# A change to a kernel

A Trainium2 kernel in raw Bass. Each change is traced through the code before it is run; then its result is given, and at the end why.

## The inputs

The reference program's inputs, by name, type and shape:

~~~text
L0_attn_x: float32 [1, 2048, 128]
L0_attn_kernel: float32 [3, 16, 128, 64]
L0_attn_WO: float32 [1, 1024, 128]
L0_ffn_W1: float32 [512, 128]
L0_ffn_b1: float32 [512]
L0_ffn_W2: float32 [128, 512]
L0_ffn_b2: float32 [128]
L1_attn_qkv_w: float32 [3072, 128]
L1_attn_out_w: float32 [128, 1024]
L1_attn_bias_p: float32 [16, 1, 1]
L1_attn_bias_a: float32 [16, 1, 1]
L1_attn_rope_freqs: float32 [32]
L1_ffn_Wr: float32 [128, 8]
L1_ffn_br: float32 [8]
L1_ffn_ln_g: float32 [128]
L1_ffn_ln_b: float32 [128]
L1_ffn_W1: float32 [8, 128, 512]
L1_ffn_b1: float32 [8, 512]
L1_ffn_W2: float32 [8, 512, 128]
L1_ffn_b2: float32 [8, 128]
~~~

## The kernel

This version passes the check below. Parts that the changes do not touch are left out, as marked.

~~~python
import concourse.bass as bass
from concourse import mybir
from contextlib import ExitStack
F32 = mybir.dt.float32
F16 = mybir.dt.float16
BF16 = mybir.dt.bfloat16
ALU = mybir.AluOpType
ACT = mybir.ActivationFunctionType
AX = mybir.AxisListType
P = 128
D = 128
S = 2048
H = 16
DH = 64
NT = S // P
QC = 512
NC = S // QC
NCH = H * NC
NS = NT // 2
# ... lines 20 to 25 stand in the diff
RING = 6
LAG = 2
ROUND = 12582912.0
LINE = 2 * S
SEGS = P // H
# ... lines 31 to 35 left out
class Memory:
    def __init__(self, nc, ctx):
        self.nc, self.ctx = nc, ctx
    def sb(self, name, shape, dt=F32):
        return self.ctx.enter_context(self.nc.sbuf_tensor(name, shape, dt))
    def ps(self, name, shape, dt=F32):
        return self.ctx.enter_context(self.nc.psum_tensor(name, shape, dt))
    def sem(self, name):
        return self.ctx.enter_context(self.nc.semaphore(name))
def flat(ap):
    return ap.rearrange("p a b -> p (a b)")
def constants_stage(nc, k, x):
    with ExitStack() as ctx:
        m = Memory(nc, ctx)
        zeroed, made, loaded = m.sem("c_zeroed"), m.sem("c_made"), m.sem("c_loaded")
        block = ctx.enter_context(nc.Block())
        @block.sync
        def _(sp):
            sp.dma_start(k.x[:, :, :], x.rearrange("a (t p) m -> p (a t) m", p=P)).then_inc(loaded, 16)
            sp.wait_ge(loaded, 16)
        @block.gpsimd
        def _(pool):
            nc.gpsimd.memset(k.ident[:, :], 0.0).then_inc(zeroed, 1)
            nc.gpsimd.memset(k.ones[:, :], 1.0)
            pool.wait_ge(zeroed, 1)
            nc.gpsimd.affine_select(out=k.ident[:, :], in_=k.ident[:, :], compare_op=ALU.not_equal, fill=1.0,
                                    base=0, pattern=[[-1, P]], channel_multiplier=1).then_inc(made, 1)
            pool.wait_ge(made, 1)
            nc.gpsimd.tensor_copy(k.ident16[:, :], k.ident[:, :])
def layernorm_stage(nc, k, tag, src, dst, dstT, affine=None):
    with ExitStack() as ctx:
        m = Memory(nc, ctx)
        stats, mv = m.sb(tag + "stats", [P, NT, 6]), m.sb(tag + "mv", [P, NT, 2])
        std, rstd = m.sb(tag + "std", [P, NT]), m.sb(tag + "rstd", [P, NT])
        tp = m.ps(tag + "tp", [P, 4, 4, P])
        stats_done, mv_done, var_done = m.sem(tag + "stats_done"), m.sem(tag + "mv_done"), m.sem(tag + "var_done")
        std_done, rstd_done, tile_done = m.sem(tag + "std_done"), m.sem(tag + "rstd_done"), m.sem(tag + "tile_done")
        turned, copied, scaled = m.sem(tag + "turned"), m.sem(tag + "copied"), m.sem(tag + "scaled")
        block = ctx.enter_context(nc.Block())
        @block.vector
        def _(ve):
# ... lines 77 to 88 left out
            for t in range(NT):
# ... lines 90 to 93 left out
                else:
                    gain, shift, _ = affine
# ... lines 96 to 101 left out
        def _(pe):
            for t in range(NT):
                pe.wait_ge(tile_done, t + 1)
                nc.tensor.transpose(tp[:, t // 4, t % 4, :], dst[:, t, :], k.ident[:, :]).then_inc(turned, 1)
        @block.scalar
        def _(act):
            act.wait_ge(var_done, 1)
            nc.scalar.activation(std[:, :], std[:, :], ACT.Sqrt).then_inc(std_done, 1)
            for g in range(4):
                act.wait_ge(turned, 4 * g + 4)
                nc.scalar.activation(dstT[:, 4 * g * P:4 * (g + 1) * P], flat(tp[:, g, :, :]), ACT.Copy)\
                   .then_inc(copied, 1)
def ternary_ffn_stage(nc, k, t_in, gate, w0, w0_loaded):
    with ExitStack() as ctx:
        m = Memory(nc, ctx)
        W1, b1, W2, b2 = (t_in["L0_ffn_" + name] for name in ("W1", "b1", "W2", "b2"))
        Wqkv, Wo = t_in["L1_attn_qkv_w"], t_in["L1_attn_out_w"]
        NW = 3 * H * DH // P
        NG = (NW + H) // 4
        w = m.sb("tf_w", [P, 2, FF])
        mag = m.sb("tf_mag", [P, 2, FF])
        part, scale = m.sb("tf_part", [P, 2]), m.sb("tf_scale", [P, 2])
# ... lines 124 to 127 left out
        room = flat(k.va[:, :, :])
        hT = room[:, 0:FT * S].rearrange("p (j s) -> p j s", j=FT)
        raw = room[:, FT * S:FT * S + NW * D].rearrange("p (t m) -> p t m", m=D)
        out2 = room[:, FT * S + NW * D:FT * S + NW * D + 2 * H * DH].rearrange("p (h a d) -> p h a d", h=H, a=2)
        pos = k.room[:, 2 * S:3 * S].bitcast(mybir.dt.int32)
        ang, turns = flat(k.acc[:, :, :]), flat(gate[:, :, :])
        freq = m.sb("tf_freq", [P, 1])
        hi, lo = m.sb("tf_hi", [P, 6]), m.sb("tf_lo", [P, 6])
# ... lines 136 to 147 stand in the diff
        block = ctx.enter_context(nc.Block())
        @block.sync
        def _(sp):
            sp.dma_start(w[:, 0, :].rearrange("p (j m) -> p j m", m=D),
                         W1.rearrange("(j p) m -> p j m", p=P)).then_inc(loaded, 16)
            sp.dma_start(w[:, 1, :], W2).then_inc(loaded, 16)
            sp.dma_start(bias1[:, :], b1.rearrange("(j p) -> p j", p=P),
                         allow_slow_non_contiguous=True).then_inc(loaded, 16)
            sp.dma_start(bias2[:, :], b2.rearrange("(a d) -> a d", a=1)).then_inc(loaded, 16)
            for q in range(P // 32):
                sp.dma_start(freq[32 * q:32 * q + 32, :], t_in["L1_attn_rope_freqs"].rearrange("(d a) -> d a", a=1),
                             allow_slow_non_contiguous=True).then_inc(freq_loaded, 16)
            for dst, src in ((k.slope, t_in["L1_attn_bias_p"]), (k.rate, t_in["L1_attn_bias_a"])):
                sp.dma_start(dst[:, :], bass.AP(src.tensor, src.offset, [[1, H], [0, P // H], [1, 1]]),
                             allow_slow_non_contiguous=True).then_inc(slopes_loaded, 16)
# ... lines 163 to 170 stand in the diff
        @block.scalar
        def _(act):
            act.wait_ge(loaded, 64)
            for i in range(2):
                nc.scalar.activation(mag[:, i, :], w[:, i, :], ACT.Abs).then_inc(mags, 1)
            for i in range(2):
                act.wait_ge(turned, i + 1)
                nc.scalar.activation(wT[:, i, :], ps[:, 1 + i, :], ACT.Copy).then_inc(copied, 1)
            for j in range(FT):
                for c in range(NC):
                    n = NC * j + c
                    act.wait_ge(up, n + 1)
                    nc.scalar.activation(hT[:, j, c * QC:(c + 1) * QC], ps[:, n % 4, :], ACT.Gelu,
                                         bias=bias1[:, j:j + 1]).then_inc(act_done, 1)
# ... lines 185 to 189 left out
            for g in range(NG):
                act.wait_ge(w_turned, g + 1)
                n = 4 * g
                if n < NW:
                    i, at = n // 8, (n % 8) * P
                    dst = k.w1[:, i, at:at + 4 * P]
                else:
                    dst = flat(k.wo1[:, n - NW:n - NW + 4, :])
                nc.scalar.activation(dst, ps[:, g % 4, :], ACT.Copy).then_inc(w_copied, 1)
# ... lines 199 to 205 left out
        def _(ve):
            done = 0
            def link(ins):
                nonlocal done
                done += 1
                ins.then_inc(chain, 1)
                ve.wait_ge(chain, done)
# ... lines 213 to 256 left out
        def _(pe):
# ... lines 258 to 284 left out
            for q in range(NT):
# ... lines 286 to 289 left out
                last = nc.tensor.matmul(o, k.ones[0:1, 0:P], bias2[:, :], start=False, stop=True)
# ... lines 291 to 297 left out
def start_weight_loads(nc, k, w, W, Wo, loaded):
    with nc.Block() as block:
        @block.sync
        def _(sp):
            for i in range(3):
                sp.dma_start(w[:, i, :].rearrange("p (h d) -> p h d", h=H),
                             W[i].rearrange("h m d -> m h d")).then_inc(loaded, 16)
            for half in range(2):
                sp.dma_start(k.wo[half * DH:(half + 1) * DH, :, :],
                             Wo[0].rearrange("(d h) m -> d h m", h=H)).then_inc(loaded, 16)
# ... lines 308 to 310 left out
def qkv_stage(nc, k, layer, w, rope=None):
    rotate = rope is not None
    with ExitStack() as ctx:
# ... lines 314 to 319 left out
        NB = 4
        ps = m.ps(g + "ps", [P, NB, 1024])
        oh, ol = m.sb(g + "oh", [P, 2, S], F16), m.sb(g + "ol", [P, 2, S], F16)
        t1 = m.sb(g + "t1", [P, 3, 1024]) if rotate else None
        t2 = m.sb(g + "t2", [P, 3, 1024]) if rotate else None
        chain, turned, peaked = m.sem(g + "chain"), m.sem(g + "turned"), m.sem(g + "peaked")
        job, high, low, stored = m.sem(g + "job"), m.sem(g + "high"), m.sem(g + "low"), [m.sem(g + "stored0"), m.sem(g + "stored1")]
# ... lines 327 to 332 stand in the diff
        @block.sync
        def _(sp):
            if layer == 0:
                sp.wait_ge(line_done, 1)
                sp.dma_start(k.bias_line.rearrange("h (s i) -> (h s) i", i=SEG), k.line[:, :]).then_inc(line_stored, 16)
            for n in range(2 * (H // 2)):
                pr, i = divmod(n, 2)
                sp.wait_ge(high, NV + 2 * n + 2)
                sp.wait_ge(low, NV + 2 * n + 2)
                sp.dma_start(k.qk_high[i, pr], oh[:, n % 2, :]).then_inc(stored[n % 2], 16)
                sp.dma_start(k.qk_low[i, pr], ol[:, n % 2, :]).then_inc(stored[n % 2], 16)
            for b in range(2):
                sp.wait_ge(stored[b], 32 * (H // 2))
            if layer == 0:
                sp.wait_ge(line_stored, 16)
        @block.vector
        def _(ve):
            done = 0
            def link(ins):
                nonlocal done
                done += 1
                ins.then_inc(chain, 1)
                ve.wait_ge(chain, done)
            if layer == 0:
                ve.wait_ge(turned, 1)
                link(nc.vector.reduce_max(peak[:, :], ps[0:6, 0, 0:P], AX.X))
                link(nc.vector.tensor_scalar(peak[:, :], peak[:, :], PEAK_MIN, None, ALU.max))
                nc.vector.tensor_scalar(diag[:, :], k.ident[0:6, 0:6], peak[:, 0:1], None, ALU.mult).then_inc(scaled, 1)
# ... lines 361 to 387 left out
            for j, (pr, i, half) in enumerate(pairs):
# ... lines 389 to 408 left out
                nc.vector.tensor_tensor(ol[:, b, sl], ps[:, n % NB, :], oh[:, b, sl], ALU.subtract).then_inc(low, 1)
# ... lines 410 to 416 left out
        def _(act):
            for n in range(NV):
                act.wait_ge(job, n + 1)
                nc.scalar.activation(k.va[:, n, 0:512], ps[:, n % NB, 0:512], ACT.Copy).then_inc(high, 1)
            for j, (pr, i, half) in enumerate(pairs):
# ... lines 422 to 425 left out
                if rotate:
                    act.wait_ge(rot, j + 1)
                    src = t1[:, j % 3, :]
                else:
# ... lines 430 to 438 stand in the diff
                    nc.gpsimd.tensor_tensor(t1[:, j % 3, :], t1[:, j % 3, :], t2[:, j % 3, :], ALU.add)\
                      .then_inc(rot, 1)
            else:
                pool.wait_ge(sloped, 1)
                nc.gpsimd.tensor_scalar(k.line[:, :], k.line[:, :], k.slope[:, 0:1], None, ALU.mult).then_inc(line_done, 1)
        @block.tensor
        def _(pe):
            if layer == 0:
                nc.tensor.transpose(ps[0:6, 0, 0:P], k.amax[:, :], k.ident[:, :]).then_inc(turned, 1)
                pe.wait_ge(scaled, 1)
                nc.tensor.matmul(ps[:, 1, 0:6], k.ones[0:6, 0:P], diag[:, :], start=True, stop=True).then_inc(peaked, 1)
                pe.wait_ge(wready, 1)
            for n in range(NV):
# ... lines 452 to 454 left out
                for c in range(2):
                    last = nc.tensor.matmul(ps[:, n % NB, c * 512:(c + 1) * 512], k.xnT[:, n * P:(n + 1) * P],
                                            w[:, 2, c * 512:(c + 1) * 512], start=True, stop=True)
                last.then_inc(job, 1)
            pe.wait_ge(wready, 2 if rotate else 3)
            for j, (pr, i, half) in enumerate(pairs):
                if rotate:
# ... lines 462 to 466 left out
                    for c in range(2):
                        q0 = half * 1024 + c * 512
                        for u, mat in enumerate((w, wsw)):
                            last = nc.tensor.matmul(ps[:, 2 * (j % 2) + u, c * 512:(c + 1) * 512],
# ... lines 471 to 482 left out
def attention_stage(nc, k, layer, bias=False):
    with ExitStack() as ctx:
# ... lines 485 to 495 left out
        prob = k.room[:, :].rearrange("p (r w) -> p r w", r=RING)
# ... lines 497 to 503 left out
        ones_set, loaded = m.sem(g + "ones_set"), m.sem(g + "loaded")
# ... lines 505 to 507 left out
        st_ready, exp_done, added = m.sem(g + "st_ready"), m.sem(g + "exp_done"), m.sem(g + "added")
# ... lines 509 to 514 left out
        block = ctx.enter_context(nc.Block())
# ... lines 516 to 519 left out
        def _(sp):
            for h in range(H):
                if h >= 1:
                    sp.wait_ge(loaded, 16 * loads * h)
                if h >= 2:
                    sp.wait_ge(st_read, NS * NC * (h - 1))
                at = slice((h % 2) * S, (h % 2 + 1) * S)
                pr, half = h // 2, slice((h % 2) * DH, (h % 2 + 1) * DH)
                for low in (slice(0, DH), slice(DH, P)):
                    sp.dma_start(qh[low, at], k.qk_high[0, pr][half, :]).then_inc(loaded, 16)
                    sp.dma_start(kh[low, at], k.qk_high[1, pr][half, :]).then_inc(loaded, 16)
                    sp.dma_start(ql[low, at], k.qk_low[0, pr][half, :]).then_inc(loaded, 16)
                    sp.dma_start(kl[low, at], k.qk_low[1, pr][half, :]).then_inc(loaded, 16)
                if bias:
                    sp.dma_start(tab[:, h % 2, :], k.bias_rows(h)).then_inc(loaded, 16)
# ... lines 535 to 743 left out
        def _(pool):
# ... lines 745 to 750 left out
            for n in range(NCH):
# ... lines 752 to 754 left out
                for s in range(1, pool_adds + 1):
                    step = NS * n + s
                    pool.wait_ge(exp_done, step + 1)
                    first = prob[:, (step - 1) % RING, :] if s == 1 else t
                    if s >= 2:
                        pool.wait_ge(summed, pool_adds * n + s - 1)
                    nc.gpsimd.tensor_tensor(t, first, prob[:, step % RING, :], ALU.add).then_inc(summed, 1)
                pool.wait_ge(summed, pool_adds * (n + 1))
                nc.gpsimd.tensor_tensor(t[:, 0:QC], t[:, 0:QC], t[:, QC:2 * QC], ALU.add).then_inc(folded, 1)
def combine_stage(nc, k, layer, gate, out=None):
    with ExitStack() as ctx:
        m = Memory(nc, ctx)
        prod, summed, stored = m.sem(f"m{layer}_prod"), m.sem(f"m{layer}_sum"), m.sem(f"m{layer}_stored")
        block = ctx.enter_context(nc.Block())
        @block.vector
        def _(ve):
            for t in range(NT):
                nc.vector.tensor_tensor(k.acc[:, t, :], k.acc[:, t, :], gate[:, t, :], ALU.mult).then_inc(prod, 1)
            for t in range(NT):
                ve.wait_ge(prod, t + 1)
                nc.vector.tensor_tensor(k.x[:, t, :], k.x[:, t, :], k.acc[:, t, :], ALU.add).then_inc(summed, 1)
        if out is not None:
            @block.sync
            def _(sp):
                o = out.rearrange("a (t p) m -> p (a t) m", p=P)
                for q in range(4):
# ... lines 781 to 843 stand in the diff
            def link(ins):
                nonlocal done
                done += 1
                ins.then_inc(chain, 1)
# ... lines 848 to 979 stand in the diff
    with ExitStack() as ctx:
        m = Memory(nc, ctx)
        k = Shared()
        k.x = m.sb("x", [P, NT, D])
        k.room = m.sb("room", [P, RING * 2 * QC])
        k.xn = k.room[:, 0:NT * D].rearrange("p (t d) -> p t d", d=D)
        k.xnT = k.room[:, NT * D:NT * D + S]
        k.acc = m.sb("acc", [P, NT, D])
        k.gate = m.sb("gate", [P, NT, D])
        k.va = m.sb("va", [P, NT, H * DH])
        k.wo = m.sb("wo", [P, H, D])
# ... lines 991 to 996 stand in the diff
        k.qk_low = nc.dram_tensor("qk_low", (2, H // 2, P, S), F16, kind="Internal").ap()
        k.bias_line = nc.dram_tensor("bias_line", (H, LINE), F32, kind="Internal").ap()
        def bias_rows(h):
            rows = bass.AP(k.bias_line.tensor, 0, [[LINE, H], [1, P], [1, BW]])
            return rows[bass.ds(h, 1)].rearrange("a p w -> (a p) w")
        k.bias_rows = bias_rows
        with (nc.sbuf_tensor("w1", [P, 3, H * DH], F32) as w1, nc.sbuf_tensor("wo1", [P, H, D], F32) as wo1,
              nc.sbuf_tensor("rope", [P, 2, S], F32) as table):
            k.w1, k.wo1, k.table = w1, wo1, table
            with nc.sbuf_tensor("w0", [P, 3, H * DH], F32) as w, nc.semaphore("w0_loaded") as w_loaded:
                constants_stage(nc, k, t["L0_attn_x"])
                start_weight_loads(nc, k, w, t["L0_attn_kernel"], t["L0_attn_WO"], w_loaded)
                layernorm_stage(nc, k, "n0_", k.x, k.xn, k.xnT)
                ternary_ffn_stage(nc, k, t, k.gate, w, w_loaded)
                qkv_stage(nc, k, 0, w)
# ... lines 1012 to 1018 stand in the diff
_INS = ['L0_attn_x', 'L0_attn_kernel', 'L0_attn_WO', 'L0_ffn_W1', 'L0_ffn_b1', 'L0_ffn_W2', 'L0_ffn_b2',
        'L1_attn_qkv_w', 'L1_attn_out_w', 'L1_attn_bias_p', 'L1_attn_bias_a', 'L1_attn_rope_freqs',
        'L1_ffn_Wr', 'L1_ffn_br', 'L1_ffn_ln_g', 'L1_ffn_ln_b', 'L1_ffn_W1', 'L1_ffn_b1', 'L1_ffn_W2', 'L1_ffn_b2']
def kernel(**inputs):
# ... lines 1023 to 1036 left out
~~~

## The check

Each version is built for the chip and then run in the instruction-level simulator with its race detector on. The run must end, and the outputs must be finite and agree with the reference within bounds. A version can fail by a data race, a semaphore race, a deadlock, NaN or inf, wrong values, a read of memory that it has not written, or a refusal by the build. The simulator fills memory that was never written with NaN and refuses most reads of bytes that still belong to an earlier tile. The race detector takes semaphore waits and drains, with what follows from them, as order. Queue order serves between TensorE's matmuls and transposes, except in the row-tile case below; on another engine it does not order a compute instruction's write after an earlier compute instruction's read, whatever the distance. It also counts as data races, when nothing orders them, two engines on one PSUM bank and 32-partition quadrant, reads included; two matmuls from different row tiles of one tiling mode into one bank and quadrant; and two Pool instructions in which different Q7 cores both read or both write the same 16 partitions, the cores being counted from each operand's start partition. A wait on an engine's compute instruction covers its earlier compute instructions. Most reads of SBUF or PSUM bytes last written under another tensor's name are refused, padding included.

## Change 1, to the kernel above

~~~diff
--- before.py
+++ after.py
@@ -20,6 +20,7 @@
 FF = 512
 FT = FF // P
 NE = 8
+TL = NT + NE - 1
 LN_EPS = 1e-05
 PEAK_MIN = 1e-15
 MAXROW = P
@@ -136,12 +137,14 @@
         place, segment = m.sb("tf_place", [P, 1]), m.sb("tf_segment", [P, 1])
         placei = m.sb("tf_placei", [P, 1], mybir.dt.int32)
         linei = m.sb("tf_linei", [P, SEG], mybir.dt.int32)
+        blank = m.sb("tf_blank", [P, D])
         ps = m.ps("tf_ps", [P, 8, 512])
         raw_loaded, out_loaded, freq_loaded, slopes_loaded = (m.sem("tf_raw_loaded"), m.sem("tf_out_loaded"),
                                                               m.sem("tf_freq_loaded"), m.sem("tf_slopes_loaded"))
         positions, reduced, sines, lined, logged = (m.sem("tf_positions"), m.sem("tf_reduced"), m.sem("tf_sines"),
                                                     m.sem("tf_lined"), m.sem("tf_logged"))
         w_turned, w_copied = m.sem("tf_w_turned"), m.sem("tf_w_copied")
+        blanked, cleared = m.sem("tf_blanked"), m.sem("tf_cleared")
         loaded, mags, summed, scaled = m.sem("tf_loaded"), m.sem("tf_mags"), m.sem("tf_summed"), m.sem("tf_scaled")
         chain, turned, copied = m.sem("tf_chain"), m.sem("tf_turned"), m.sem("tf_copied")
         up, act_done, down, gated = m.sem("tf_up"), m.sem("tf_act"), m.sem("tf_down"), m.sem("tf_gated")
@@ -163,8 +166,13 @@
             sp.dma_start(raw[:, :, :], Wqkv.rearrange("(t p) m -> p t m", p=P)).then_inc(raw_loaded, 16)
             for half in range(2):
                 sp.dma_start(out2[:, :, half, :], Wo.rearrange("m (h d) -> m h d", h=H)).then_inc(out_loaded, 16)
+            sp.wait_ge(blanked, 1)
+            sp.dma_start(k.sorted_in.rearrange("(i p) d -> p i d", p=P),
+                         blank[:, :].unsqueeze(1).broadcast_to([P, TL, D])).then_inc(cleared, 16)
+            sp.wait_ge(cleared, 16)
         @block.gpsimd
         def _(pool):
+            nc.gpsimd.memset(blank[:, :], 0.0).then_inc(blanked, 1)
             nc.gpsimd.iota(pos, pattern=[[1, S]], base=0, channel_multiplier=0).then_inc(positions, 1)
             nc.gpsimd.iota(placei[:, :], pattern=[[1, 1]], base=0, channel_multiplier=1).then_inc(positions, 1)
             nc.gpsimd.iota(linei[:, :], pattern=[[1, SEG]], base=-(S - 1), channel_multiplier=0).then_inc(positions, 1)
@@ -327,6 +335,7 @@
         wready, scaled = m.sem(g + "wready"), m.sem(g + "scaled")
         prod, rot = m.sem(g + "prod"), m.sem(g + "rot")
         sloped, line_done, line_stored = m.sem(g + "sloped"), m.sem(g + "line_done"), m.sem(g + "line_stored")
+        gathered = m.sem(g + "gathered") if rotate else None
         NV = NT
         pairs = [(pr, i, half) for pr in range(H // 2) for i in range(2) for half in range(2)]
         block = ctx.enter_context(nc.Block())
@@ -430,9 +439,17 @@
                     act.wait_ge(job, n + 1)
                     src = ps[:, n % NB, :]
                 nc.scalar.activation(oh[:, b, half * 1024:(half + 1) * 1024], src, ACT.Copy).then_inc(high, 1)
+            if rotate:
+                act.wait_ge(gathered, 16 * NT)
+                for q in range(NT):
+                    nc.scalar.activation(k.gate[:, q, :], k.gate[:, q, :], ACT.Silu, scale=k.prob[:, q:q + 1])
         @block.gpsimd
         def _(pool):
             if rotate:
+                for q in range(NT):
+                    nc.gpsimd.indirect_dma_start(k.gate[:, q, :], None, k.sorted_out[:, :],
+                                                 bass.IndirectOffsetOnAxis(ap=k.spot[:, q:q + 1], axis=0))\
+                      .then_inc(gathered, 16)
                 nc.gpsimd.tensor_copy(flat(k.wo[:, :, :]), flat(k.wo1[:, :, :]))
                 for j in range(len(pairs)):
                     pool.wait_ge(prod, 2 * j + 2)
@@ -781,63 +798,82 @@
                     sp.wait_ge(summed, 4 * q + 4)
                     sp.dma_start(o[:, 4 * q:4 * q + 4, :], k.x[:, 4 * q:4 * q + 4, :]).then_inc(stored, 16)
                 sp.wait_ge(stored, 64)
-def experts_stage(nc, k, t):
+def experts_stage(nc, k, t, fetched):
     with ExitStack() as outer:
         mo = Memory(nc, outer)
-        nT = mo.sb("ex_nT", [D, S])
-        onehot = mo.sb("ex_onehot", [P, NT, NE])
-        oneT, oneT16 = mo.sb("ex_oneT", [NE, S]), mo.sb("ex_oneT16", [NE, S], F16)
-        prob = mo.sb("ex_prob", [P, NT])
+        tiles = mo.sb("ex_tiles", [P, TL], mybir.dt.int32)
+        hot = mo.sb("ex_hot", [NE, TL])
         w1 = mo.sb("ex_w1", [D, NE, FF])
-        w2 = flat(k.va[:, :, :])[:, 2 * (NE + FT) * QC:2 * (NE + FT) * QC + FT * NE * D]
-        w2 = w2.rearrange("p (j e d) -> p j e d", j=FT, e=NE)
-        gain, shift = mo.sb("ex_gain", [P, D]), mo.sb("ex_shift", [P, D])
-        affine_loaded, weights_loaded = mo.sem("ex_affine_loaded"), mo.sem("ex_weights_loaded")
-        def start_loads(sp):
+        scattered, weights_loaded = mo.sem("ex_scattered"), mo.sem("ex_weights_loaded")
+        w2 = flat(k.va[:, :, :])[:, 0:FT * NE * D].rearrange("p (j e d) -> p j e d", j=FT, e=NE)
+        route_stage(nc, k, t, tiles, hot, w1, w2, scattered, weights_loaded)
+        expert_tiles_stage(nc, k, t, tiles, hot, w1, w2, scattered, weights_loaded, fetched)
+def route_stage(nc, k, t, tiles, hot, w1, w2, scattered, weights_loaded):
+    with ExitStack() as ctx:
+        m = Memory(nc, ctx)
+        wr, br = m.sb("rt_w", [D, NE]), m.sb("rt_b", [P, NE])
+        gain, shift = m.sb("rt_gain", [P, D]), m.sb("rt_shift", [P, D])
+        stats, mv = m.sb("rt_stats", [P, NT, 6]), m.sb("rt_mv", [P, NT, 2])
+        std, rstd = m.sb("rt_std", [P, NT]), m.sb("rt_rstd", [P, NT])
+        logit, rank = m.sb("rt_logit", [P, NT, NE]), m.sb("rt_rank", [P, NT, NE])
+        ranki = m.sb("rt_ranki", [P, NT, NE], mybir.dt.int32)
+        e, top = m.sb("rt_e", [P, NT, NE]), m.sb("rt_top", [P, NT])
+        onehot = m.sb("rt_onehot", [P, NT, NE])
+        before = m.sb("rt_before", [P, 2, 2 * NT, NE])
+        ends = m.sb("rt_ends", [P, 2, 2 * NE])
+        counti = m.sb("rt_counti", [P, TL], mybir.dt.int32)
+        count, owner = m.sb("rt_count", [P, TL]), m.sb("rt_owner", [P, TL])
+        reached = m.sb("rt_reached", [P, TL, NE])
+        namei, name = m.sb("rt_namei", [NE, 1], mybir.dt.int32), m.sb("rt_name", [NE, 1])
+        spot = m.sb("rt_spot", [P, NT])
+        tri = m.sb("rt_tri", [P, P])
+        ps = m.ps("rt_ps", [P, NT, NE])
+        pos = m.ps("rt_pos", [P, NT, NE])
+        tot = m.ps("rt_tot", [P, NE])
+        loaded, affine_loaded, made, counted, chain = (m.sem("rt_loaded"), m.sem("rt_affine"), m.sem("rt_made"),
+                                                       m.sem("rt_counted"), m.sem("rt_chain"))
+        shifted, exped, added, ranked = m.sem("rt_shifted"), m.sem("rt_exped"), m.sem("rt_added"), m.sem("rt_ranked")
+        stats_done, mv_done, var_done = m.sem("rt_stats_done"), m.sem("rt_mv_done"), m.sem("rt_var_done")
+        std_done, placed, tile_done, scaled = (m.sem("rt_std_done"), m.sem("rt_placed"), m.sem("rt_tile_done"),
+                                               m.sem("rt_scaled"))
+        block = ctx.enter_context(nc.Block())
+        @block.sync
+        def _(sp):
+            sp.dma_start(wr[:, :], t["L1_ffn_Wr"]).then_inc(loaded, 16)
+            sp.dma_start(br[:, :], t["L1_ffn_br"].partition_broadcast(P)).then_inc(loaded, 16)
             sp.dma_start(gain[:, :], t["L1_ffn_ln_g"].partition_broadcast(P)).then_inc(affine_loaded, 16)
             sp.dma_start(shift[:, :], t["L1_ffn_ln_b"].partition_broadcast(P)).then_inc(affine_loaded, 16)
             sp.dma_start(w1[:, :, :], t["L1_ffn_W1"].rearrange("e m f -> m e f")).then_inc(weights_loaded, 16)
             for j in range(FT):
                 sp.dma_start(w2[:, j, :, :], t["L1_ffn_W2"][:, j * P:(j + 1) * P, :].rearrange("e f d -> f e d"))\
                   .then_inc(weights_loaded, 16)
-        router_stage(nc, k, t, onehot, oneT, oneT16, prob, start_loads)
-        layernorm_stage(nc, k, "n2_", k.xn, k.acc, nT, affine=(gain[:, :], shift[:, :], affine_loaded))
-        expert_products_stage(nc, k, t, nT, onehot, oneT, oneT16, prob, w1, w2, weights_loaded)
-def router_stage(nc, k, t, onehot, oneT, oneT16, prob, start_loads):
-    with ExitStack() as ctx:
-        m = Memory(nc, ctx)
-        wr, br = m.sb("rt_w", [D, NE]), m.sb("rt_b", [1, NE])
-        logit, rank = m.sb("rt_logit", [P, NT, NE]), m.sb("rt_rank", [P, NT, NE])
-        ranki = m.sb("rt_ranki", [P, NT, NE], mybir.dt.int32)
-        e, top = m.sb("rt_e", [P, NT, NE]), m.sb("rt_top", [P, NT])
-        ps = m.ps("rt_ps", [P, NT, NE])
-        tp = m.ps("rt_tp", [NE, 4, 512])
-        loaded, made, counted, chain = m.sem("rt_loaded"), m.sem("rt_made"), m.sem("rt_counted"), m.sem("rt_chain")
-        shifted, exped, chosen, turned, copied = (m.sem("rt_shifted"), m.sem("rt_exped"), m.sem("rt_chosen"),
-                                                  m.sem("rt_turned"), m.sem("rt_copied"))
-        block = ctx.enter_context(nc.Block())
-        @block.sync
-        def _(sp):
-            sp.dma_start(wr[:, :], t["L1_ffn_Wr"]).then_inc(loaded, 16)
-            sp.dma_start(br[:, :], t["L1_ffn_br"].rearrange("(a e) -> a e", a=1)).then_inc(loaded, 16)
-            start_loads(sp)
         @block.gpsimd
         def _(pool):
             nc.gpsimd.iota(ranki[:, :, :], pattern=[[0, NT], [-1, NE]], base=NE, channel_multiplier=0)\
               .then_inc(counted, 1)
+            nc.gpsimd.iota(counti[:, :], pattern=[[1, TL]], base=0, channel_multiplier=0).then_inc(counted, 1)
+            nc.gpsimd.iota(namei[:, :], pattern=[[1, 1]], base=0, channel_multiplier=1).then_inc(counted, 1)
+            nc.gpsimd.affine_select(out=tri[:, :], in_=k.ones[:, :], compare_op=ALU.is_gt, fill=0.0,
+                                    base=0, pattern=[[1, P]], channel_multiplier=-1).then_inc(counted, 1)
+            nc.gpsimd.memset(before[:, :, 0:NT, :], 0.0).then_inc(counted, 1)
+            nc.gpsimd.memset(ends[:, :, 0:NE], 0.0).then_inc(counted, 1)
+            pool.wait_ge(placed, 1)
+            for q in range(NT):
+                pool.wait_ge(tile_done, q + 1)
+                nc.gpsimd.indirect_dma_start(k.sorted_in[:, :], bass.IndirectOffsetOnAxis(ap=k.spot[:, q:q + 1], axis=0),
+                                             k.acc[:, q, :], None).then_inc(scattered, 16)
         @block.tensor
         def _(pe):
             pe.wait_ge(loaded, 32)
             for q in range(NT):
-                nc.tensor.matmul(ps[:, q, :], k.xnT[:, q * P:(q + 1) * P], wr[:, :], start=(q == 0), stop=False,
-                                 skip_group_check=True)
-                last = nc.tensor.matmul(ps[:, q, :], k.ones[0:1, 0:P], br[:, :], start=False, stop=True,
-                                        skip_group_check=True)
+                last = nc.tensor.matmul(ps[:, q, :], k.xnT[:, q * P:(q + 1) * P], wr[:, :], start=True, stop=True)
             last.then_inc(made, 1)
-            pe.wait_ge(chosen, 1)
-            for q in range(NT):
-                last = nc.tensor.transpose(tp[:, q // 4, (q % 4) * P:(q % 4 + 1) * P], onehot[:, q, :], k.ident[:, :])
-            last.then_inc(turned, 1)
+            pe.wait_ge(counted, 6)
+            pe.wait_ge(added, 1)
+            nc.tensor.matmul(tot[:, :], k.ones[:, :], before[:, 0, 2 * NT - 1, :], start=True, stop=True)
+            nc.tensor.matmul(flat(pos[:, :, :]), tri[:, :], flat(onehot[:, :, :]), start=True, stop=False)
+            nc.tensor.matmul(flat(pos[:, :, :]), k.ones[:, :], flat(before[:, 0, NT - 1:2 * NT - 1, :]),
+                             start=False, stop=True).then_inc(ranked, 1)
         @block.vector
         def _(ve):
             done = 0
@@ -848,132 +884,210 @@
                 ve.wait_ge(chain, done)
             def over(ap):
                 return ap.unsqueeze(2).broadcast_to([P, NT, NE])
+            for q in range(NT):
+                nc.vector.bn_stats(stats[:, q, :], k.xn[:, q, :]).then_inc(stats_done, 1)
+            for q in range(NT):
+                ve.wait_ge(stats_done, q + 1)
+                nc.vector.bn_aggr(mv[:, q, :], stats[:, q, :]).then_inc(mv_done, 1)
+            ve.wait_ge(mv_done, NT)
+            nc.vector.tensor_scalar(std[:, :], mv[:, :, 1], LN_EPS, None, ALU.add).then_inc(var_done, 1)
+            ve.wait_ge(counted, 6)
+            link(nc.vector.tensor_copy(rank[:, :, :], ranki[:, :, :]))
+            link(nc.vector.tensor_copy(count[:, :], counti[:, :]))
+            link(nc.vector.tensor_copy(name[:, :], namei[:, :]))
             ve.wait_ge(made, 1)
-            link(nc.vector.tensor_copy(logit[:, :, :], ps[:, :, :]))
+            ve.wait_ge(loaded, 32)
+            link(nc.vector.tensor_tensor(logit[:, :, :], ps[:, :, :], br[:, :].unsqueeze(1).broadcast_to([P, NT, NE]),
+                                         ALU.add))
             link(nc.vector.tensor_reduce(top[:, :], logit[:, :, :], AX.X, ALU.max))
             nc.vector.tensor_tensor(e[:, :, :], logit[:, :, :], over(top[:, :]), ALU.subtract).then_inc(shifted, 1)
-            ve.wait_ge(counted, 1)
-            link(nc.vector.tensor_copy(rank[:, :, :], ranki[:, :, :]))
             link(nc.vector.tensor_tensor(logit[:, :, :], logit[:, :, :], over(top[:, :]), ALU.is_ge))
             link(nc.vector.tensor_tensor(logit[:, :, :], logit[:, :, :], rank[:, :, :], ALU.mult))
             link(nc.vector.tensor_reduce(top[:, :], logit[:, :, :], AX.X, ALU.max))
-            nc.vector.tensor_tensor(onehot[:, :, :], logit[:, :, :], over(top[:, :]), ALU.is_equal).then_inc(chosen, 1)
+            link(nc.vector.tensor_tensor(onehot[:, :, :], logit[:, :, :], over(top[:, :]), ALU.is_equal))
+            link(nc.vector.tensor_copy(before[:, 1, NT:2 * NT, :], onehot[:, :, :]))
+            for i, back in enumerate((1, 2, 4, 8)):
+                src, dst = before[:, (i + 1) % 2, :, :], before[:, i % 2, :, :]
+                if back == 1:
+                    src = before[:, 1, :, :]
+                link(nc.vector.tensor_tensor(dst[:, NT:2 * NT, :], src[:, NT:2 * NT, :],
+                                             src[:, NT - back:2 * NT - back, :], ALU.add))
+            nc.vector.tensor_copy(before[:, 0, NT:2 * NT, :], before[:, 1, NT:2 * NT, :]).then_inc(added, 1)
+            ve.wait_ge(std_done, 1)
+            link(nc.vector.reciprocal(rstd[:, :], std[:, :]))
+            ve.wait_ge(ranked, 1)
+            link(nc.vector.tensor_scalar(ends[:, 0, NE:2 * NE], tot[:, :], 1.0 / P,
+                                         (P - 1.0) / P - 0.5 + 0.5 / P, ALU.mult, ALU.add))
+            link(nc.vector.tensor_scalar(ends[:, 0, NE:2 * NE], ends[:, 0, NE:2 * NE], ROUND, ROUND,
+                                         ALU.add, ALU.subtract))
+            for i, back in enumerate((1, 2, 4)):
+                src, dst = ends[:, i % 2, :], ends[:, (i + 1) % 2, :]
+                link(nc.vector.tensor_tensor(dst[:, NE:2 * NE], src[:, NE:2 * NE], src[:, NE - back:2 * NE - back],
+                                             ALU.add))
+            first = ends[:, 1, NE - 1:2 * NE - 1].unsqueeze(1).broadcast_to([P, NT, NE])
+            link(nc.vector.scalar_tensor_tensor(logit[:, :, :], first, float(P), pos[:, :, :], ALU.mult, ALU.add))
+            link(nc.vector.tensor_tensor(logit[:, :, :], logit[:, :, :], onehot[:, :, :], ALU.mult))
+            link(nc.vector.tensor_reduce(spot[:, :], logit[:, :, :], AX.X, ALU.add))
+            nc.vector.tensor_copy(k.spot[:, :], spot[:, :]).then_inc(placed, 1)
+            ve.wait_ge(affine_loaded, 32)
+            for q in range(NT):
+                nc.vector.tensor_scalar(k.acc[:, q, :], k.xn[:, q, :], mv[:, q, 0:1], rstd[:, q:q + 1],
+                                        ALU.subtract, ALU.mult).then_inc(scaled, 1)
+                ve.wait_ge(scaled, 2 * q + 1)
+                nc.vector.tensor_tensor(k.acc[:, q, :], k.acc[:, q, :], gain[:, :], ALU.mult).then_inc(scaled, 1)
+                ve.wait_ge(scaled, 2 * q + 2)
+                nc.vector.tensor_tensor(k.acc[:, q, :], k.acc[:, q, :], shift[:, :], ALU.add).then_inc(tile_done, 1)
+            last = ends[:, 1, NE:2 * NE].unsqueeze(1).broadcast_to([P, TL, NE])
+            link(nc.vector.tensor_tensor(reached[:, :, :], count[:, :].unsqueeze(2).broadcast_to([P, TL, NE]), last,
+                                         ALU.is_ge))
+            link(nc.vector.tensor_reduce(owner[:, :], reached[:, :, :], AX.X, ALU.add))
+            link(nc.vector.tensor_scalar(owner[:, :], owner[:, :], NE - 1.0, None, ALU.min))
+            link(nc.vector.tensor_copy(tiles[:, :], owner[:, :]))
+            link(nc.vector.tensor_scalar(hot[:, :], owner[0:NE, :], name[:, 0:1], None, ALU.is_equal))
             ve.wait_ge(exped, 1)
-            link(nc.vector.tensor_reduce(prob[:, :], e[:, :, :], AX.X, ALU.add))
-            link(nc.vector.reciprocal(prob[:, :], prob[:, :]))
+            link(nc.vector.tensor_reduce(k.prob[:, :], e[:, :, :], AX.X, ALU.add))
+            link(nc.vector.reciprocal(k.prob[:, :], k.prob[:, :]))
         @block.scalar
         def _(act):
+            act.wait_ge(var_done, 1)
+            nc.scalar.activation(std[:, :], std[:, :], ACT.Sqrt).then_inc(std_done, 1)
             act.wait_ge(shifted, 1)
             nc.scalar.activation(e[:, :, :], e[:, :, :], ACT.Exp).then_inc(exped, 1)
-            act.wait_ge(turned, 1)
-            for c in range(4):
-                nc.scalar.activation(oneT[:, c * 512:(c + 1) * 512], tp[:, c, :], ACT.Copy).then_inc(copied, 1)
-                nc.scalar.activation(oneT16[:, c * 512:(c + 1) * 512], tp[:, c, :], ACT.Copy).then_inc(copied, 1)
-def expert_products_stage(nc, k, t, nT, onehot, oneT, oneT16, prob, w1, w2, weights_loaded):
+def expert_tiles_stage(nc, k, t, tiles, hot, w1, w2, scattered, weights_loaded, fetched):
     with ExitStack() as ctx:
         m = Memory(nc, ctx)
         b1, b2 = m.sb("ep_b1", [NE, FF]), m.sb("ep_b2", [NE, D])
-        pick = m.sb("ep_pick", [NE, NE, P], F16)
-        room = flat(k.va[:, :, :])
-        masked = room[:, 0:2 * NE * QC].rearrange("p (b e q) -> p b e q", b=2, e=NE)
-        hT = room[:, 2 * NE * QC:2 * (NE + FT) * QC].rearrange("p (b j q) -> p b j q", b=2, j=FT)
-        mk = m.ps("ep_mk", [P, 2, QC])
-        up = m.ps("ep_up", [P, 2, QC])
-        dn = m.ps("ep_dn", [P, 2, 512])
-        bb = m.ps("ep_bb", [P, 512])
-        loaded, picked, spread, maskd = m.sem("ep_loaded"), m.sem("ep_picked"), m.sem("ep_spread"), m.sem("ep_masked")
-        up_done, relu_done, dn_done, sum_done = m.sem("ep_up"), m.sem("ep_relu"), m.sem("ep_dn"), m.sem("ep_sum")
-        biased, chain, gated = m.sem("ep_biased"), m.sem("ep_chain"), m.sem("ep_gated")
-        y = k.acc
+        b1t = m.sb("ep_b1t", [P, FT, TL])
+        room = flat(k.va[:, :, :])[:, FT * NE * D:]
+        xs = room[:, 0:TL * D].rearrange("p (i d) -> p i d", d=D)
+        xsT = room[:, TL * D:2 * TL * D].rearrange("p (i q) -> p i q", q=P)
+        ys = room[:, 2 * TL * D:3 * TL * D].rearrange("p (i d) -> p i d", d=D)
+        hT = room[:, 3 * TL * D:3 * TL * D + 2 * FF].rearrange("p (b j q) -> p b j q", b=2, j=FT)
+        w1i = m.sb("ep_w1i", [P, 2, FF])
+        tp = m.ps("ep_tp", [P, 2, 4, P])
+        up = m.ps("ep_up", [P, 2, 2, 512])
+        dn = m.ps("ep_dn", [P, 2, 4, D])
+        bt = flat(dn[:, 1, :, :])[:, 0:FT * TL].rearrange("p (j i) -> p j i", j=FT)
+        loaded, xs_loaded, turned, xs_copied = (m.sem("ep_loaded"), m.sem("ep_xs_loaded"), m.sem("ep_turned"),
+                                                m.sem("ep_xs_copied"))
+        spread, b1_copied, up_done = m.sem("ep_spread"), m.sem("ep_b1_copied"), m.sem("ep_up_done")
+        w1_picked = m.sem("ep_w1_picked")
+        relu_act, relu_dve, dn_done, y_copied = (m.sem("ep_relu_act"), m.sem("ep_relu_dve"), m.sem("ep_dn_done"),
+                                                 m.sem("ep_y_copied"))
         block = ctx.enter_context(nc.Block())
+        NG = (TL + 3) // 4
+        def members(g):
+            return range(4 * g, min(4 * g + 4, TL))
         @block.sync
         def _(sp):
             sp.dma_start(b1[:, :], t["L1_ffn_b1"]).then_inc(loaded, 16)
             sp.dma_start(b2[:, :], t["L1_ffn_b2"]).then_inc(loaded, 16)
+            sp.wait_ge(scattered, 16 * NT)
+            for g in range(NG):
+                a, b = 4 * g, members(g)[-1] + 1
+                sp.dma_start(xs[:, a:b, :], k.sorted_in[a * P:b * P, :].rearrange("(i p) d -> p i d", p=P))\
+                  .then_inc(xs_loaded, 16)
+                if g % 2 == 1 or g == NG - 1:
+                    sp.wait_ge(xs_loaded, 16 * (g + 1))
+            for g in range(NG):
+                a, b = 4 * g, members(g)[-1] + 1
+                sp.wait_ge(y_copied, g + 1)
+                sp.dma_start(k.sorted_out[a * P:b * P, :].rearrange("(i p) d -> p i d", p=P), ys[:, a:b, :])\
+                  .then_inc(fetched, 16)
+            sp.wait_ge(fetched, 16 * NG)
         @block.tensor
         def _(pe):
-            pe.wait_ge(picked, 1)
-            def masks(c):
-                for e in range(NE):
-                    n = NE * c + e
-                    if n >= 2:
-                        pe.wait_ge(maskd, n - 1)
-                    nc.tensor.matmul(mk[:, n % 2, :], pick[:, e, :], oneT16[:, c * QC:(c + 1) * QC],
-                                     start=True, stop=True).then_inc(spread, 1)
-            masks(0)
             pe.wait_ge(loaded, 32)
+            for j in range(FT):
+                last = nc.tensor.matmul(bt[:, j, :], b1[:, j * P:(j + 1) * P], hot[:, :], start=True, stop=True)
+            last.then_inc(spread, 1)
+            owners = [pe.value_load(tiles[0:1, i:i + 1], min_val=0, max_val=NE - 1) for i in range(TL)]
+            def turn(g):
+                if g % 2 == 0:
+                    pe.wait_ge(xs_loaded, 16 * min(g + 2, NG))
+                if g >= 2:
+                    pe.wait_ge(xs_copied, g - 1)
+                for i in members(g):
+                    last = nc.tensor.transpose(tp[:, g % 2, i % 4, :], xs[:, i, :], k.ident[:, :])
+                last.then_inc(turned, 1)
+            def upward(i):
+                if i % 4 == 0:
+                    pe.wait_ge(xs_copied, i // 4 + 1)
+                pe.wait_ge(w1_picked, i + 1)
+                if i >= 2:
+                    pe.wait_ge(relu_act, i - 1)
+                    pe.wait_ge(relu_dve, i - 1)
+                for j in range(FT):
+                    last = nc.tensor.matmul(up[:, i % 2, j // 2, (j % 2) * P:(j % 2 + 1) * P], w1i[:, i % 2, j * P:(j + 1) * P], xsT[:, i, :],
+                                            start=True, stop=True)
+                last.then_inc(up_done, 1)
+            def downward(i):
+                g = i // 4
+                o = dn[:, g % 2, i % 4, :]
+                if i % 4 == 0 and g >= 2:
+                    pe.wait_ge(y_copied, g - 1)
+                nc.tensor.matmul(o, hot[:, i:i + 1].broadcast_to([NE, P]), b2[:, :], start=True, stop=False)
+                pe.wait_ge(relu_act, i + 1)
+                pe.wait_ge(relu_dve, i + 1)
+                for j in range(FT):
+                    w = w2[:, j, bass.ds(owners[i], 1), :].rearrange("p a d -> p (a d)")
+                    last = nc.tensor.matmul(o, hT[:, i % 2, j, :], w, start=False, stop=(j == FT - 1))
+                last.then_inc(dn_done, 1)
+            turn(0)
             pe.wait_ge(weights_loaded, 16 * (1 + FT))
-            for c in range(NC):
-                pe.wait_ge(maskd, NE * (c + 1))
-                for j in range(FT):
-                    n = FT * c + j
-                    if n >= 2:
-                        pe.wait_ge(relu_done, n - 1)
-                    nc.tensor.matmul(up[:, n % 2, :], b1[:, j * P:(j + 1) * P], oneT[:, c * QC:(c + 1) * QC],
-                                     start=True, stop=False)
-                    for e in range(NE):
-                        last = nc.tensor.matmul(up[:, n % 2, :], w1[:, e, j * P:(j + 1) * P], masked[:, c % 2, e, :],
-                                                start=False, stop=(e == NE - 1))
-                    last.then_inc(up_done, 1)
-                if c + 1 < NC:
-                    masks(c + 1)
-                pe.wait_ge(relu_done, FT * (c + 1))
-                for q in range(4):
-                    n = 4 * c + q
-                    if n >= 1:
-                        pe.wait_ge(sum_done, n)
-                    nc.tensor.matmul(bb[:, 0:D], oneT[:, n * P:(n + 1) * P], b2[:, :], start=True, stop=True)
-                    for half in range(2):
-                        for j in range(FT):
-                            last = nc.tensor.matmul(
-                                dn[:, half, :], hT[:, c % 2, j, q * P:(q + 1) * P],
-                                w2[:, j, 4 * half:4 * half + 4, :].rearrange("p e d -> p (e d)"),
-                                start=(j == 0), stop=(j == FT - 1))
-                    last.then_inc(dn_done, 1)
+            for i in range(TL):
+                if i % 4 == 0 and i // 4 + 1 < NG:
+                    turn(i // 4 + 1)
+                upward(i)
+                if i >= 1:
+                    downward(i - 1)
+            downward(TL - 1)
+        @block.gpsimd
+        def _(pool):
+            pool.wait_ge(weights_loaded, 16 * (1 + FT))
+            for i in range(TL):
+                owner = pool.value_load(tiles[0:1, i:i + 1], min_val=0, max_val=NE - 1)
+                if i >= 2:
+                    pool.wait_ge(up_done, i - 1)
+                nc.gpsimd.tensor_copy(w1i[:, i % 2, :], w1[:, bass.ds(owner, 1), :].rearrange("p a f -> p (a f)"))                  .then_inc(w1_picked, 1)
+        @block.scalar
+        def _(act):
+            act.wait_ge(spread, 1)
+            nc.scalar.activation(b1t[:, :, :], bt[:, :, :], ACT.Copy).then_inc(b1_copied, 1)
+            act.wait_ge(b1_copied, 1)
+            def copy_x(g):
+                act.wait_ge(turned, g + 1)
+                n = len(members(g))
+                nc.scalar.activation(xsT[:, 4 * g:4 * g + n, :], tp[:, g % 2, 0:n, :], ACT.Copy).then_inc(xs_copied, 1)
+            copy_x(0)
+            for i in range(TL):
+                if i % 4 == 0 and i // 4 + 1 < NG:
+                    copy_x(i // 4 + 1)
+                act.wait_ge(up_done, i + 1)
+                if i >= 2:
+                    act.wait_ge(dn_done, i - 1)
+                for j in range(2):
+                    last = nc.scalar.activation(hT[:, i % 2, j, :], up[:, i % 2, 0, j * P:(j + 1) * P], ACT.Relu,
+                                                bias=b1t[:, j, i:i + 1])
+                last.then_inc(relu_act, 1)
         @block.vector
         def _(ve):
-            nc.vector.tensor_copy(pick[:, :, :], k.ident[0:NE, 0:NE].unsqueeze(2).broadcast_to([NE, NE, P]))\
-              .then_inc(picked, 1)
-            def mask(c):
-                for e in range(NE):
-                    n = NE * c + e
-                    ve.wait_ge(spread, n + 1)
-                    nc.vector.tensor_tensor(masked[:, c % 2, e, :], mk[:, n % 2, :], nT[:, c * QC:(c + 1) * QC],
-                                            ALU.mult).then_inc(maskd, 1)
-            mask(0)
-            done = 0
-            for c in range(NC):
-                if c + 1 < NC:
-                    if c >= 1:
-                        ve.wait_ge(up_done, FT * c)
-                    mask(c + 1)
-                for q in range(4):
-                    n = 4 * c + q
-                    ve.wait_ge(dn_done, n + 1)
-                    nc.vector.tensor_copy(y[:, n, :], bb[:, 0:D]).then_inc(chain, 1)
-                    done += 1
-                    for e in range(NE):
-                        ve.wait_ge(chain, done)
-                        ins = nc.vector.scalar_tensor_tensor(
-                            y[:, n, :], dn[:, e // 4, (e % 4) * D:(e % 4 + 1) * D], onehot[:, n, e:e + 1],
-                            y[:, n, :], ALU.mult, ALU.add)
-                        if e < NE - 1:
-                            ins.then_inc(chain, 1)
-                            done += 1
-                        else:
-                            ins.then_inc(sum_done, 1)
-        @block.scalar
-        def _(act):
-            for c in range(NC):
-                if c >= 2:
-                    act.wait_ge(dn_done, 4 * (c - 1))
-                for j in range(FT):
-                    n = FT * c + j
-                    act.wait_ge(up_done, n + 1)
-                    nc.scalar.activation(hT[:, c % 2, j, :], up[:, n % 2, :], ACT.Relu).then_inc(relu_done, 1)
-            for n in range(NT):
-                act.wait_ge(sum_done, n + 1)
-                nc.scalar.activation(k.gate[:, n, :], y[:, n, :], ACT.Silu, scale=prob[:, n:n + 1]).then_inc(gated, 1)
+            ve.wait_ge(b1_copied, 1)
+            def copy_y(g):
+                ve.wait_ge(dn_done, members(g)[-1] + 1)
+                n = len(members(g))
+                nc.vector.tensor_copy(ys[:, 4 * g:4 * g + n, :], dn[:, g % 2, 0:n, :]).then_inc(y_copied, 1)
+            for i in range(TL):
+                ve.wait_ge(up_done, i + 1)
+                if i >= 2:
+                    ve.wait_ge(dn_done, i - 1)
+                for j in range(2, FT):
+                    last = nc.vector.tensor_scalar(hT[:, i % 2, j, :], up[:, i % 2, 1, (j - 2) * P:(j - 1) * P], b1t[:, j, i:i + 1], 0.0,
+                                                   ALU.add, ALU.max)
+                last.then_inc(relu_dve, 1)
+                if i % 4 == 0 and i >= 4:
+                    copy_y(i // 4 - 1)
+            copy_y(NG - 1)
 class Shared:
     pass
 def build(nc, t, out):
@@ -991,6 +1105,9 @@
         k.sscale = m.sb("sscale", [P, 2])
         k.slope, k.rate, k.line = m.sb("slope", [P, 1]), m.sb("rate", [P, 1]), m.sb("line", [P, SEG])
         k.amax = m.sb("amax", [P, 6])
+        k.spot, k.prob = m.sb("spot", [P, NT], mybir.dt.uint32), m.sb("prob", [P, NT])
+        k.sorted_in = nc.dram_tensor("sorted_in", (TL * P, D), F32, kind="Internal").ap()
+        k.sorted_out = nc.dram_tensor("sorted_out", (TL * P, D), F32, kind="Internal").ap()
         k.ident, k.ident16 = m.sb("ident", [P, P]), m.sb("ident16", [P, P], F16)
         k.ones = m.sb("ones", [P, P])
         k.qk_high = nc.dram_tensor("qk_high", (2, H // 2, P, S), F16, kind="Internal").ap()
@@ -1012,7 +1129,8 @@
             attention_stage(nc, k, 0)
             combine_stage(nc, k, 0, k.gate)
             layernorm_stage(nc, k, "n1_", k.x, k.xn, k.xnT)
-            experts_stage(nc, k, t)
+            with nc.semaphore("fetched") as fetched:
+                experts_stage(nc, k, t, fetched)
             qkv_stage(nc, k, 1, w1, rope=table)
         attention_stage(nc, k, 1, bias=True)
         combine_stage(nc, k, 1, k.gate, out)
~~~

### Trace

1. The diff, hunk by hunk.
 - `TL = NT + NE - 1` = 23.
 - Ternary stage: adds `blank`, semaphores `blanked` and `cleared`, a Pool memset and an SP DMA that zeroes `k.sorted_in`.
 - `qkv_stage`: adds `gathered`, sixteen indirect loads into `k.gate`, sixteen Silu activations.
 - The router and products stages go; `route_stage` replaces the router and takes in the `n2_` layer norm. New buffers include `before`, `ends`, `spot`, `tri`, PSUM `pos` and `tot`.
 - `expert_tiles_stage` uses PSUM `tp`, `up`, `dn`, and keeps `xs`, `xsT`, `ys`, `hT` inside `k.va`.
 - `build`: adds `k.spot`, `k.prob`, DRAM `sorted_in` and `sorted_out`, and the `fetched` semaphore.

2. Is 23 tiles enough, and does the zero fill land first? The sum of ceil(c_e/128) over eight experts with 2048 tokens is at most 16 + 7 = 23. `blank` is set by `memset(...).then_inc(blanked, 1)`, SP waits, then `sp.wait_ge(cleared, 16)` ends the DMA inside its block. The scatter comes stages later. Closed.

3. Are the prefix sums right? `before[:, 1, NT:]` receives `onehot`; the passes go 1→0, 0→1, 1→0, 0→1 with back = 1, 2, 4, 8, so the result is in slot 1 and is copied to slot 0. The zero halves come from a Pool memset counted in `counted` = 6, which Vector awaits. `tri` keeps ones where i - p > 0, so `pos` counts earlier rows in the tile; index NT-1 of `before` is zero for tile 0. `tot` sums index 31 over all partitions. Good.

4. Is the ceiling right? The added constant is 0.9921875 - 0.5 + 0.00390625 = 0.49609375. Count 0 gives 0.496 → 0; 1 gives 0.504 → 1; 128 gives 1.496 → 1; 129 gives 1.504 → 2. The scan over `ends` goes 0→1, 1→0, 0→1, leaving inclusive ends in slot 1, which `first` and `last` read. Correct.

5. Do `ps`, `pos`, `tot` clash if they share a bank? PE waits `added` before it writes `tot` and `pos`, and `added` follows Vector's read of `ps`. Vector waits `ranked` before reading `tot`. The accumulating `pos` pair is adjacent, so no other start flag clears its bits. The Trainium skill's PSUM page says a start clears bits, not data, so completed results stay. Closed.

6. Vector's sequence around `logit`, where the old `rank` copy was moved. The old order was: `e` = `logit` - `top` with `.then_inc(shifted, 1)`; `ve.wait_ge(counted, 1)`; `link(tensor_copy(rank...))`; then `link(tensor_tensor(logit, logit, over(top), ALU.is_ge))`. The link on `rank` made Vector wait for an instruction later than the read in `e`, and such a wait covers earlier instructions. In the new version the `rank` copy sits before `ve.wait_ge(made, 1)`. The printed neighbours are now:
 `nc.vector.tensor_tensor(e[:, :, :], logit[:, :, :], over(top[:, :]), ALU.subtract).then_inc(shifted, 1)`
 `link(nc.vector.tensor_tensor(logit[:, :, :], logit[:, :, :], over(top[:, :]), ALU.is_ge))`.

7. Does anything order the second instruction's write of `logit` after the first's read? The chain value awaited before the first belongs to the `top` reduction, which precedes `e`. `shifted` is awaited only by ScalarE. `link` waits after the instruction it wraps, so the wait on `is_ge` comes too late. No drain stands between. Both cover all of `logit[:, :, :]`, 128 elements per partition. The check states that on an engine other than TensorE queue order does not order a write after an earlier read. The pair is unordered on every schedule.

8. Could the later write of `top` be a second case? It follows two links after `e`, so it is covered. `e` itself is rewritten by ScalarE after `shifted`, and Vector reads it after `exped`. Both closed.

9. Layer-norm part: `std` is written, waited by ScalarE through `var_done`, and read after `std_done`. Each `k.acc` tile has `scaled` at 2q+1 and 2q+2 and then `tile_done`; Pool scatters tile q after q+1 and after `placed`. The last scatters are awaited by `sp.wait_ge(scattered, 16 * NT)` in the next stage. Fine.

10. Expert stage space and slots. `w2` takes 4096 of the 16384 elements of `k.va`; 3·23·128 + 1024 = 9856 fits in the remaining 12288. PSUM is 2 + 4 + 2 = 8 banks. ScalarE reads `up[..., 0, :]` and Vector `up[..., 1, :]`, in different banks.

11. Handshakes. At i = 0 and 1 there is no slot reuse; at i = 2 PE waits `relu_act` and `relu_dve` ≥ 1, Pool waits `up_done` ≥ 1. At i = 8, `downward` needs `y_copied` ≥ 1, made by Vector at i = 4 after `dn_done` ≥ 4. The final group has tiles 20 to 22, and `copy_y(5)` needs `dn_done` ≥ 23, which `downward(22)` gives. `xs_loaded` is awaited at 32, 64 and 96, full totals of each pair. `bt` lies in `dn` bank 1, first overwritten at tile 4, after ScalarE's `b1_copied` copy. No cycle appears.

12. Gather: all 23 tiles of `sorted_out` are written and SP waits `fetched` = 96 before the block ends. ScalarE waits `gathered` = 256 before Silu. Whether 23 live registers on PE fit is not shown and the Trainium skill does not say; the verdict does not rest on it.

13. Weighing: routing arithmetic, slots and handshakes hold. The moved `rank` copy took with it the only wait that covered the read of `logit` for `e` before its in-place overwrite by `is_ge`. The forecast is a data race in `route_stage` on `logit`, reported whatever the schedule.

Verdict before the run: it fails with a data race (chance of passing: 6 in 100).

### Result

The version passed the check. It also gave the right result on a Trainium2 chip.

## Why change 1 passed

A near version failed with a data race:

~~~text
PsumBankConflict: PSUM bank conflict (core 0): Activation READ(ep_up) and the earlier DVE READ(ep_up) both use PSUM bank 2, partitions 0-31, and nothing orders them: the earlier instruction is DVE instruction #1327 and engine Activation is only synchronized with DVE instructions through #1325.
[cut]
~~~

From that version to this one:

~~~diff
--- before.py
+++ after.py
@@ -966,7 +966,7 @@
         w1i = m.sb("ep_w1i", [P, 2, FF])
         tp = m.ps("ep_tp", [P, 2, 4, P])
-        up = m.ps("ep_up", [P, 2, FT, P])
+        up = m.ps("ep_up", [P, 2, 2, 512])
         dn = m.ps("ep_dn", [P, 2, 4, D])
-        bt = m.ps("ep_bt", [P, FT, TL])
+        bt = flat(dn[:, 1, :, :])[:, 0:FT * TL].rearrange("p (j i) -> p j i", j=FT)
         loaded, xs_loaded, turned, xs_copied = (m.sem("ep_loaded"), m.sem("ep_xs_loaded"), m.sem("ep_turned"),
                                                 m.sem("ep_xs_copied"))
@@ -1019,5 +1019,5 @@
                     pe.wait_ge(relu_dve, i - 1)
                 for j in range(FT):
-                    last = nc.tensor.matmul(up[:, i % 2, j, :], w1i[:, i % 2, j * P:(j + 1) * P], xsT[:, i, :],
+                    last = nc.tensor.matmul(up[:, i % 2, j // 2, (j % 2) * P:(j % 2 + 1) * P], w1i[:, i % 2, j * P:(j + 1) * P], xsT[:, i, :],
                                             start=True, stop=True)
                 last.then_inc(up_done, 1)
@@ -1068,5 +1068,5 @@
                     act.wait_ge(dn_done, i - 1)
                 for j in range(2):
-                    last = nc.scalar.activation(hT[:, i % 2, j, :], up[:, i % 2, j, :], ACT.Relu,
+                    last = nc.scalar.activation(hT[:, i % 2, j, :], up[:, i % 2, 0, j * P:(j + 1) * P], ACT.Relu,
                                                 bias=b1t[:, j, i:i + 1])
                 last.then_inc(relu_act, 1)
@@ -1083,5 +1083,5 @@
                     ve.wait_ge(dn_done, i - 1)
                 for j in range(2, FT):
-                    last = nc.vector.tensor_scalar(hT[:, i % 2, j, :], up[:, i % 2, j, :], b1t[:, j, i:i + 1], 0.0,
+                    last = nc.vector.tensor_scalar(hT[:, i % 2, j, :], up[:, i % 2, 1, (j - 2) * P:(j - 1) * P], b1t[:, j, i:i + 1], 0.0,
                                                    ALU.add, ALU.max)
                 last.then_inc(relu_dve, 1)
~~~

The riskiest access is the concurrent Relu. After `up_done`, ScalarE reads columns j = 0, 1 and Vector reads j = 2, 3, with no wait between the two engines.

The PSUM page of the Trainium skill and the message give the rule: two engines must not be on one bank and quadrant unordered, reads included. In the near version, `[P, 2, FT, P]` makes each parity 4·128 fp32 = 2 KiB, one bank. The message names that pair: Activation READ and DVE READ of `ep_up`, bank 2, partitions 0-31.

`up = m.ps("ep_up", [P, 2, 2, 512])` gives each engine's half its own 2 KiB bank. The matmul and both readers follow with `j // 2`, `0` and `1`.

The total is then 2 + 4 + 2 = 8 banks, so `bt` moves into `dn[:, 1]` (4·23 = 92 columns). ScalarE copies it out before its first `xs_copied`, which PE awaits in `upward(0)`. `downward(4)` is the first to overwrite that bank.

No printed wait orders `e`'s read of `logit` before the in-place `is_ge` write. The run reported nothing there. That the detector accepts this because `is_ge` reads the same bytes itself is only a guess, not run.

The trace in hindsight. Step 13 went wrong. Step 7 says "The pair is unordered on every schedule", and step 13 turned that into a certain report. Step 6 correctly found that the moved `rank` copy took a wait with it, but the stated queue-order rule was assumed to make the detector report an in-place overwrite that follows a read of the same `logit` by the same engine. The run contradicts that forecast, and no printed wait explains it.

The printed code showed a reason for caution: `is_ge` takes `logit` as input and output with the same pattern as `e`. On the chip, the Trainium skill's VectorE page puts the DRAIN after the last input is consumed, but adds that an instruction that is not held starts earlier, so it does not settle the pair. The chip's right result is one observation.

Steps 10 and 11 had the deciding facts right: separate `up` banks, eight banks in all, and `bt` copied before reuse. Their recounts hold.

To carry over. When two engines split one matmul result between them, count bytes per bank for each engine's slice, then check the order around any buffer folded into another bank to make room.
